# Two-head graph attention over chunks of edges with normalised node outputs

A Trainium2 kernel in raw Bass, and a series of changes to it. Each change is traced through the code, then its result is given.

The kernel walks 200000 edges in 49 chunks of 16 groups of 256. Pool gathers each chunk's source rows into `gat[c % 2]` (SP loads those of the final tile), SP loads edge features into `bt[c % 2]`, PE turns these and accumulates attention scores in `sT_ps`, and DVE adds rows and turned features into `edge[c % 2]`. DVE finds the score maxima with segmented scans and ACT takes the exponentials. PE then sums the weighted edges of each group over a window of 32 nodes in PSUM, and finished blocks of nodes are normalised while later chunks run. Counted semaphores order the engines; within DVE, `step` issues an instruction and then waits on its count, while `also` only counts it.

## The inputs

The reference program's inputs, by name, type and shape:

~~~text
x: float32 [12500, 64]
src: int32 [200000]
dst: int32 [200000]
edge_attr_64: float32 [200000, 64]
L0_gnn_W: float32 [64, 128]
L0_gnn_attn_l: float32 [2, 64]
L0_gnn_attn_r: float32 [2, 64]
L0_gnn_bn_gamma: float32 [64]
L0_gnn_bn_beta: float32 [64]
~~~

## The kernel

This version passes the check below. Parts that the changes do not touch are left out, as marked.

~~~python
import concourse.bass as bass
from concourse import mybir
from contextlib import ExitStack
N, E, F, H = 12500, 200000, 64, 2
P = 128
EPP = 2
GROUP = P * EPP
WIN = 32
CG = 16
CT = CG * EPP
NQ = 4
GQ, TQ = CG // NQ, CT // NQ
RAW = 2
LEAD = 5
CHUNK = CG * GROUP
OC = P // CG
NCH = -(-E // CHUNK)
NGR = -(-E // GROUP)
NGP = NCH * CG
RP = 112
RG = NGP // RP
assert RP * RG == NGP
FULL = E // GROUP
TAIL = E - FULL * GROUP
assert FULL + 1 == NGR
FH = F + H
NB4 = 4
NOG = -(-NCH // OC)
OWC = H * OC * NB4
EPAD = NGP * GROUP
NACC = N + WIN
NP_, NB = 125, 100
assert NP_ * NB == N
PS = (0, 112, 125)
EW_ROWS = 12512
F1 = F + 1
BIG = 1.0e37
NEG_SLOPE, LN_EPS, BN_EPS = 0.2, 1e-5, 1e-5
BP = 96
GT = 125
SROW = H + H * (F + 1)
assert E % GT == 0 and N % GT == 0
NR = 2
ZBL = NP_ * NR
NZ = N // ZBL
assert NZ * ZBL == N
LAG = 2
BN6 = 6
PRE = NZ - 6
NH = N // EPP
ROW_BUFS = 4
ROW_FIRST = NCH - 1
BATCH = 16
BATCHES = (3, 2)
ROW_SPAN, ROW_SHARE = 8, 5
COL_G = 12
COL_FIRST = NCH
COL_BUFS = 4
COL_BATCH = 32
COL_BATCHES = (6, 1)
COL_ROUND = sum(COL_BATCHES)
def col_tiles(c):
    if c < COL_FIRST:
        return []
    return [(j, COL_G) for j in range(1 if c % 4 == 1 or c == NCH - 1 else EPP)]
def cols_upto(c):
    return sum(len(col_tiles(i)) for i in range(c + 1))
def col_batches_upto(c):
    n = cols_upto(c) * P // COL_BATCH
    return n - n // COL_ROUND, n // COL_ROUND
def row_tiles(c):
    if c < ROW_FIRST:
        return []
    if c == NCH - 1:
        return [(0, NGR - 1 - c * CG)]
    m = c - ROW_FIRST
    return [(EPP - 1, CG - 1)] if (m + 1) * ROW_SHARE // ROW_SPAN > m * ROW_SHARE // ROW_SPAN else []
ROW_CHUNKS = [c for c in range(NCH) if row_tiles(c)]
def rows_of_tile(c, j, g):
    return min(P, E - (c * CG + g) * GROUP - j * P)
def rows_due(n):
    return sum(rows_of_tile(c, *row_tiles(c)[0]) for c in ROW_CHUNKS[n % ROW_BUFS:n + 1:ROW_BUFS])
ZIN = NZ - 1
def z_upto(c):
    return max(0, min(c - LAG + 1 + 2 * (c == NCH - 1), ZIN))
def gnn_kernel(nc, x, src, dst, ea, w_l, gb_l, src_l, src_q, src_c, dst_l, dst_pad, dst_n, dst_r, base_l, base_q, base_o, ea_t, out):
    f32, i32, u8 = mybir.dt.float32, mybir.dt.int32, mybir.dt.uint8
    ALU, ACT, AX = mybir.AluOpType, mybir.ActivationFunctionType, mybir.AxisListType
    def view(ap, dims, off=0):
        return bass.AP(ap.tensor, ap.offset + off, [list(ap.ap[0])] + [list(d) for d in dims])
    with ExitStack() as ctx:
        def sb(name, shape, dt=f32):
            return ctx.enter_context(nc.sbuf_tensor(name, shape, dt))
        def sem(name):
            return ctx.enter_context(nc.semaphore(name))
        h_tab = nc.dram_tensor("h_tab", (N, FH), f32, kind="Internal").ap()
        er_tab = nc.dram_tensor("er_tab", ((EW_ROWS + WIN) * H,), f32, kind="Internal").ap()
        hT_tab = nc.dram_tensor("hT_tab", (F, N), f32, kind="Internal").ap()
        state_tab = nc.dram_tensor("state_tab", (N, SROW), f32, kind="Internal").ap()
        acc = sb("acc", [P, H, NACC])
        accf = acc[:, :, :].rearrange("p h n -> p (h n)")
        GS, ES, BS = CT * FH, CT * F1, CG // 2 * GROUP
        XR = GS + ES + BS
# ... lines 104 to 110 left out
        Z_IN = NZ - 5
        HALF = F // H
        CP = P - HALF
# ... lines 114 to 149 left out
        sdif = sb("sdif", [R2, GROUP])
        pT = sb("pT", [R2, GROUP])
        drow_i = sb("drow_i", [R2, GROUP + 2], i32)
        pen = sb("pen", [R2, GROUP + 1])
        pen_first = sb("pen_first", [R2, GROUP])
        pen_last = sb("pen_last", [R2, GROUP])
        lanes = sb("lanes", [P, max(3 * GROUP, NGP)])
        scans = lanes[0:R2, 0:2 * GROUP]
        fw, bw = scans[:, 0:GROUP], scans[:, GROUP:2 * GROUP]
        mx = lanes[0:R2, 2 * GROUP:3 * GROUP]
        bases = lanes[BP:BP + 1, 0:NGP].bitcast(i32)
        TAILC, HEADC, CONNF, LINKF, CONNB, LINKB = range(6)
        ends = sb("ends", [R2, 6, R2])
        rows = sb("rows", [R2, 6, R2])
        tail_in = sb("tail_in", [1, H, CG + 1])
        head_in = sb("head_in", [1, H, CG + 1])
        carry = sb("carry", [R2, 2, R2])
        cin, cout = (carry[0:1, i, :].rearrange("p (h g) -> p h g", h=H) for i in range(2))
        cc = sb("cc", [R2, 2, R2])
# ... lines 169 to 180 left out
        BOTH, MU, AVG, DEV, VAR, STD, SCALE, SHIFT = (slice(a, b) for a, b in ((0, 2), (2, 3), (3, 4), (4, 5), (5, 6), (6, 7),
# ... lines 182 to 184 left out
        GW = GROUP + 1
# ... lines 186 to 214 left out
        CLEAR = [(taken[0], H * NACC), (0, NB * F), (NB * F, 2 * NB * F), (2 * NB * F, taken[0])]
# ... lines 216 to 233 left out
        pt = [ctx.enter_context(nc.psum_tensor(f"pt{i}", [P, 512], f32)) for i in range(2)]
        p_s = ctx.enter_context(nc.psum_tensor("p_s", [P, 512], f32))
        p_m = ctx.enter_context(nc.psum_tensor("p_m", [P, 512], f32))
        p_r = ctx.enter_context(nc.psum_tensor("p_r", [P, 512], f32))
        p_q = ctx.enter_context(nc.psum_tensor("p_q", [P, 512], f32))
        po = [ctx.enter_context(nc.psum_tensor(f"po{i}", [P, 512], f32)) for i in range(2)]
# ... lines 240 to 252 left out
        QS = [(0, 24), (24, 48), (48, 72), (72, 100)]
        TURN = [(0, 2)] + [(b, b + 4) for b in range(2, NZ, 4)]
        assert TURN[-1][1] == NZ
        AFF = [(0, 2), (2, 6), (6, 10), (10, 18), (18, 26), (26, 38), (38, NZ)]
        OUT = [(0, 2), (2, 6), (6, 14), (14, 22), (22, 30), (30, 38), (38, 46), (46, NZ)]
# ... lines 258 to 263 left out
        drw_in = sem("drw_in")
        bases_in = sem("bases_in")
        bt_in = [sem(f"bt_in{i}") for i in range(2)]
        near_in = sem("near_in")
        drow_in = sem("drow_in")
        gat_in = [[sem(f"gat_in{q}_{k}") for k in range(NQ)] for q in range(2)]
        htab_in = sem("htab_in")
        ertab_in = sem("ertab_in")
        offs_in = sem("offs_in")
        offs_ok = sem("offs_ok")
        rows_in = [sem(f"rows_in{i}") for i in range(ROW_BUFS)]
        coffs_in = sem("coffs_in")
        coffs_ok = sem("coffs_ok")
# ... lines 277 to 368 left out
        r_kept = sem("r_kept")
        def base_regs(c, g0, g1, which=mybir.EngineType.DVE):
            return list(nc.values_load_multi_w_load_instructions(
                bases[0:1, c * CG + g0:c * CG + g1], engines=[which], min_val=0, max_val=N,
                skip_runtime_bounds_check_because="bases was clamped to [0, N] when it was made")[1])
        def groups_in(c):
            return min(CG, NGR - c * CG)
# ... lines 376 to 379 left out
        def sum_home(c, g):
            if c < NCH - 1:
                return po[g // 8], (g % 8) * H * WIN
            return (po[0], po[1], pt[1], p_s)[g // 4], (g % 4) * H * WIN
        SUMS = 2 * (NCH - 1) + len(sums_of(NCH - 1))
        def tiles_of(c, k):
            return [(j, g) for g in range(k * GQ, (k + 1) * GQ) for j in range(EPP)
                    if (c * CG + g) * GROUP + j * P < E
                    and (j, g) not in row_tiles(c) + col_tiles(c)]
# ... lines 389 to 393 left out
        assert len(col_batches) <= COL_ROUND * (NCH - COL_FIRST)
        def col_regs(c, o0, o1, which):
            return nc.values_load_multi_w_load_instructions(
                coffs[c:c + 1, o0:o1], engines=[which], min_val=0, max_val=N - 1,
                skip_runtime_bounds_check_because="src and dst hold numbers of nodes")[1]
        h_bytes = h_tab.rearrange("n f -> (n f)").bitcast(u8)
        def gathers_upto(c, k):
            return sum(len(tiles_of(i, k)) for i in range(c % 2, c + 1, 2))
        def if_flag(eng, which):
            eng.wait_ge(flag_ok, 1)
            r = nc.values_load(flag, engines=[which], min_val=0, max_val=1)
            return eng.If(r != 0)
        def z_bank(b):
            return {NZ - 4: po[0], NZ - 3: pt[0], NZ - 1: po[0]}.get(b, p_q)
        assert z_upto(NCH - 2) == NZ - 4
        def z_turned(b):
            return z_bank(b)[:, NR * H * F1:NR * H * F1 + NP_]
        def z_seen(c):
            return list(range(z_upto(c - 2), z_upto(c - 1)))
        HT = [(i, min(i + 4, NB // EPP)) for i in range(0, NB // EPP, 4)]
        HT_OF = [[n for n, (i, _) in enumerate(HT) if b0 <= i * EPP < b1] for b0, b1 in QS]
# ... lines 415 to 419 left out
        def ht_bank(n):
            return view(pt[n % 2][:, :], [[NP_, 4], [1, NP_]])
        ENG = mybir.EngineType
# ... lines 423 to 425 left out
        def _(sp):
            sp.dma_start(srcI[:, 0:RAW], src_l[:, 0:RAW]).then_inc(src0_in, 16)
            sp.dma_start(srcI[:, RAW:NCH], src_l[:, RAW:NCH]).then_inc(src_in, 16)
            sp.dma_start(drw_i[0:RP], bass.AP(dst_pad.tensor, 1, [[GROUP, RP], [RP * GROUP, RG], [1, GW]])).then_inc(drw_in, 16)
            def load_bond(c):
                if c >= 2:
                    sp.wait_ge(bond_turned, NQ * (c - 1))
                    sp.wait_ge(bond_scored, c - 1)
                sp.dma_start(bt[c % 2], ea_t[c]).then_inc(bt_in[c % 2], 16)
# ... lines 435 to 442 left out
            sp.dma_start(bases[:, :], base_l.rearrange("(p e) -> p e", p=1)).then_inc(bases_in, 16)
            sp.dma_start(base_b, bass.AP(base_l.tensor, 0, [[0, P], [1, NGP]])).then_inc(base_in, 16)
            for a in range(CG // NB4):
                sp.dma_start(base_4[a * WIN:(a + 1) * WIN].rearrange("p c b -> p (c b)"),
                             bass.AP(base_q.tensor, a * NCH * NB4, [[0, WIN], [1, NCH * NB4]])).then_inc(base_in, 16)
            sp.dma_start(rel_i[:, :], dst_l[:, :]).then_inc(dst_in, 16)
            load_dst(0)
# ... lines 450 to 453 left out
            for n, (i0, i1) in enumerate(HT):
                sp.wait_ge(hT_ok, n + 1)
                for b in range(EPP):
                    sp.dma_start(hT_tab[:, b * NH + i0 * NP_:b * NH + i1 * NP_].rearrange("f (i p) -> f i p", p=NP_),
                                 hT(n)[b * F:(b + 1) * F, 0:i1 - i0, :]).then_inc(hT_out[n % 4], 16)
            sp.wait_ge(er_ok, 1)
            for p0, p1 in zip(PS, PS[1:]):
                sp.dma_start(er_tab[0:N * H].rearrange("(p b) -> p b", b=NB * H)[p0:p1],
                             er[p0:p1].rearrange("p b h -> p (b h)")).then_inc(ertab_in, 16)
            sp.dma_start(er_tab[N * H:(EW_ROWS + WIN) * H].rearrange("(p e) -> p e", p=1), zrow[:, :]).then_inc(ertab_in, 16)
            sp.wait_ge(hrow_ok, len(QS))
            for p0, p1 in zip(PS, PS[1:]):
                sp.dma_start(h_tab.rearrange("(p b) f -> p b f", b=NB)[p0:p1], hrow[p0:p1]).then_inc(htab_in, 16)
            batches = [(n, r0) for n, c in enumerate(ROW_CHUNKS) for r0 in range(0, rows_of_tile(c, *row_tiles(c)[0]), BATCH)]
            assert len(batches) <= sum(BATCHES) * (NCH - ROW_FIRST + 1)
            def load_rows(c, part):
                b0 = sum(BATCHES) * (c - ROW_FIRST + 1) + part * BATCHES[0]
                for n, r0 in batches[b0:b0 + BATCHES[part]]:
                    if n >= ROW_BUFS:
                        sp.wait_ge(e_ok, NQ * (ROW_CHUNKS[n - ROW_BUFS] + 1))
                    for p, r in enumerate(far_regs(ROW_CHUNKS[n], r0, r0 + BATCH), r0):
                        sp.dma_start(row_tile[p:p + 1, n % ROW_BUFS, :].bitcast(u8),
# ... lines 476 to 480 left out
            for i in range(4):
                sp.wait_ge(hT_out[i], 32 * len(HT[i::4]))
            for i in range(H):
                sp.dma_start(hT_cols[:, i, :], hT_tab[i * HALF:(i + 1) * HALF, :]).then_inc(cols_table_in, 16)
            sp.wait_ge(offs_ok, 1)
            sp.wait_ge(htab_in, 32)
# ... lines 487 to 493 left out
                if c >= ROW_FIRST - 1:
                    sp.wait_ge(p_turned, c)
                    load_rows(c, 1)
            sp.wait_ge(zT_ok, Z_IN)
            sp.dma_start(zT[F:P, 0:Z_IN, :], view(acc[0:F, 1, :], [[NP_, Z_IN], [1, NP_]])).then_inc(z_packed, 16)
            sp.wait_ge(sums_made, 2 * (NCH - 1))
            sp.wait_ge(elh_ok, NQ * NCH)
            for p0, p1 in zip(PS, PS[1:]):
                sp.dma_start(xres[p0:p1], x.rearrange("(p b r) f -> p b (r f)", p=NP_, r=NR)[p0:p1]).then_inc(xres_in, 16)
            sp.wait_ge(sums_added, SUMS)
            with if_flag(sp, ENG.SP):
                sp.wait_ge(q_init, 1)
                sp.dma_start(state_tab.rearrange("(p b) c -> p b c", p=GT), view(g_init, [[0, N // GT], [1, SROW]])
                             ).then_inc(q_cleared, 16)
                with sp.Fori(0, E // GT) as i:
                    sp.wait_ge(q_free, i + 1)
                    for t, sm, a in ((g_src, q_src, src), (g_dst, q_dst, dst)):
                        sp.dma_start(t, a[bass.ds(i * GT, GT)].rearrange("(p o) -> p o", o=1)).then_inc(sm, 16)
                    row = dst[bass.ds(i * GT, GT)]
                    sp.dma_start(g_row_i, row.rearrange("(o e) -> o e", o=1).broadcast_to([GT, GT])).then_inc(q_row, 16)
                    sp.dma_start(g_ea, ea[bass.ds(i * GT, GT), :]).then_inc(q_ea, 16)
                sp.wait_ge(q_free, E // GT + 1)
                with sp.Fori(0, N // GT) as b:
                    sp.wait_ge(q_state_turned, b + 1)
                    sp.dma_start(g_old, state_tab[bass.ds(b * GT, GT), :]).then_inc(q_state_in, 16)
            for i, (b0, b1) in enumerate(OUT):
                sp.wait_ge(y_ok, 1 + [t1 for _, t1 in TURN].index(b1))
                sp.dma_start(y_rows[0:PS[1], b0:b1], xres[0:PS[1], b0:b1]).then_inc(out_in, 16)
            sp.wait_ge(htab_in, 32)
            sp.wait_ge(out_in, 32 * len(OUT))
        @block.gpsimd
        def _(pool):
# ... lines 526 to 536 left out
            def keep_step(c, at):
                if c >= LEAD:
                    keep_step_late(c, at)
                elif c == RAW + 2:
                    if at == 7:
                        pool.wait_ge(sums_made, 2 * (c - 2))
                    elif at == 16:
                        pool.wait_ge(p_turned, c - 1)
                    elif at == 27:
                        pool.wait_ge(p_turned, c)
                elif c == RAW + 1:
                    if at == 4:
                        pool.wait_ge(scores_made, c - 2)
                    elif at == 11:
                        pool.wait_ge(p_turned, c - 2)
                    elif at == 19:
                        pool.wait_ge(sums_made, 2 * (c - 2))
                    elif at == 27:
                        pool.wait_ge(p_turned, c - 1)
                elif c == RAW:
                    if at == 15:
                        pool.wait_ge(own_turned, 1)
                    elif at == 22:
                        pool.wait_ge(er_added, 1)
                    elif at == 28:
                        pool.wait_ge(e_ok, NQ * RAW)
                elif c == RAW - 1 and 3 <= at <= 24 and at % 3 == 0:
                    pool.wait_ge(hT_ok, len(HT) - (25 - at) // 2)
            def keep_step_late(c, at):
                last = c == NCH - 1
                if at == 1:
                    pool.wait_ge(sums_made, 2 * (c - 1))
                elif at == (13 if last else 17):
                    pool.wait_ge(p_turned, c - (c == LEAD or last))
                elif last and at == 22:
                    pool.wait_ge(sums_made, 2 * c)
            def gather(c, k):
                q = c % 2
                if c >= 2:
                    pool.wait_ge(e_ok, NQ * (c - 2) + k + 1)
                for n, (j, g) in enumerate(tiles_of(c, k), EPP * GQ * k):
                    keep_step(c, n)
                    row = gat[q][:, j, g, 0:F] if c < RAW else gat[q][:, j, g, :]
                    pool.indirect_dma_start(out=row, out_offset=None, in_=x if c < RAW else h_tab,
                                            in_offset=bass.IndirectOffsetOnAxis(ap=srcI[:, c, j, g:g + 1], axis=0)
                                            ).then_inc(gat_in[q][k], 16)
            pool.wait_ge(src0_in, 16)
            for k in range(NQ):
                gather(0, k)
# ... lines 586 to 625 left out
        def _(act):
# ... lines 627 to 640 left out
            def evacuate(n):
                act.wait_ge(hT_made, n + 1)
                if n >= 4:
                    act.wait_ge(er_rounds, n - 3)
                    act.wait_ge(hT_out[n % 4], 32 * (n // 4))
                w = HT[n][1] - HT[n][0]
                nc.scalar.activation(hT(n)[:, 0:w, :], ht_bank(n)[:, 0:w, :], ACT.Copy).then_inc(hT_ok, 1)
# ... lines 648 to 651 left out
            def raw_squares(c):
                act.wait_ge(raw_centred, c + 1)
                nc.scalar.activation(prod, gat[c][:, :, :, 0:F], ACT.Square).then_inc(raw_squared, 1)
            def raw_roots(c):
                act.wait_ge(raw_var, c + 1)
                nc.scalar.activation(g_var, g_var, ACT.Sqrt).then_inc(raw_root, 1)
# ... lines 658 to 687 left out
            def z_keep(b, turned, kept):
                act.wait_ge(turned, b + 1)
                nc.scalar.activation(zT[:, b, :], z_turned(b), ACT.Copy).then_inc(kept, 1)
# ... lines 691 to 695 left out
            def load_cols(c):
                b0 = COL_ROUND * (c - COL_FIRST + 2)
                for cc, j, r0 in col_batches[b0:b0 + COL_BATCHES[0]]:
                    n = cols_upto(cc - 1) + j
                    if n >= COL_BUFS:
                        act.wait_ge(cols_read, n - COL_BUFS + 1)
                    for i, r in enumerate(col_regs(cc, j * P + r0, j * P + r0 + COL_BATCH, ENG.Activation), r0):
                        copied = nc.scalar.activation(view(cols[0:HALF, n % COL_BUFS, 0, i:i + 1], [[P, H]]),
                                                      view(acc[CP:P, 0, bass.ds(r, 1)], [[NACC, H]]), ACT.Copy)
                    copied.then_inc(cols_ok, 1)
            def chunk(c):
                if c == NCH - 1:
                    z_keep(NZ - 5, zT_made, zT_ok)
                if c == NCH - 1:
                    z_keep(NZ - 4, zT_made, zT_ok)
                act.wait_ge(open_diff, c + 1)
                if c:
                    act.wait_ge(open_all, c)
                nc.scalar.activation(fexp[:, :], fdif[:, :], ACT.Exp).then_inc(open_exp, 1)
                act.wait_ge(diff_ok, c + 1)
                if c:
                    act.wait_ge(p_turned, c)
                nc.scalar.activation(pT[:, :], sdif[:, :], ACT.Exp).then_inc(p_ok, 1)
                if c < NCH - 1:
                    for b in z_seen(c):
                        z_keep_halves(b)
                if COL_FIRST - 2 <= c < NCH - 2:
                    load_cols(c)
# ... lines 724 to 759 left out
        def _(pe):
            mm = nc.tensor.matmul
            def z_block(b, made, kept):
                before = [a for a in range(b) if z_bank(a) is z_bank(b)]
                if before:
                    pe.wait_ge(kept, before[-1] + 1)
                for r in range(NR):
                    for hd in range(H):
                        c0 = (r * H + hd) * F1
                        m = mm(z_bank(b)[0:NP_, c0:c0 + F1], view(acc[0:F1, hd, 0:1], [[NR, NP_]], b * ZBL + r),
                               wz[:, hd, :], start=True, stop=True)
                m.then_inc(made, 1)
# ... lines 772 to 800 left out
            def turn(c, k):
                n = NQ * c + k
                if k == 0:
                    pe.wait_ge(bt_in[c % 2], 16 * (c // 2 + 1))
                if n >= 2:
                    pe.wait_ge(e_ok, n - 1)
                if k == NQ - 1 and col_tiles(c):
                    pe.wait_ge(cols_ok, col_batches_upto(c)[0])
                    pe.wait_ge(cols_dve_ok, col_batches_upto(c)[1])
                for j in range(EPP):
                    for i in range(2):
                        at = (j * 2 + i) * P
                        m = nc.tensor.transpose(pt[n % 2][:, at:at + P], bt[c % 2][:, 2 * k + i, j * P:(j + 1) * P], ident[:, :])
                        if (j, GQ * k + 2 * i) in col_tiles(c):
                            for h in range(H):
                                m = mm(pt[n % 2][:, at + h * HALF:at + (h + 1) * HALF],
                                       cols[0:HALF, (cols_upto(c - 1) + j) % COL_BUFS, h, :], ident[0:HALF, 0:HALF],
                                       start=False, stop=True, skip_group_check=True)
                m.then_inc(bond_turned, 1)
            def bond_scores(c):
                if c:
                    pe.wait_ge(scores_ok, c)
                for i in range(CG // 2):
                    m = mm(sT_ps, wpair[:, i, :, :].rearrange("p h g -> p (h g)"), bt[c % 2][:, i, :],
                           start=(i == 0), stop=False, skip_group_check=True)
                m.then_inc(bond_scored, 1)
            def col_scores(c):
                for j, g in col_tiles(c):
                    for i in range(H):
                        m = mm(sT_ps[:, j * P:(j + 1) * P], col_w[0:HALF, i, :, :].rearrange("p h g -> p (h g)"),
                               cols[0:HALF, (cols_upto(c - 1) + j) % COL_BUFS, i, :], start=False, stop=False,
                               skip_group_check=True)
                    m.then_inc(cols_read, 1)
            def own_turn():
                pe.wait_ge(own_in, 16 * NOG)
# ... lines 836 to 843 left out
            def near_scores(c):
                pe.wait_ge(near_ok, c + 1)
                for b in range(NB4):
                    m = mm(sT_ps, er_st[:, b, :, :].rearrange("p h g -> p (h g)"), ohT[:, b, :], start=False, stop=False,
                           skip_group_check=True)
                m.then_inc(er_added, 1)
            def far_scores(c):
                pe.wait_ge(elh_ok, NQ * (c + 1))
                for j in range(EPP):
                    m = mm(sT_ps[:, j * P:(j + 1) * P], elh[:, c % 2, j, :, :].rearrange("p h g -> p (h g)"), ident[:, :],
                           start=False, stop=True, skip_group_check=True)
                m.then_inc(scores_made, 1)
            pe.wait_ge(hT_ok, len(HT))
            turn(0, 0)
            turn(0, 1)
# ... lines 859 to 870 left out
            def chunk(c):
                new_z = range(z_upto(c - 1), z_upto(c)) if c >= LAG else range(0)
                if c == NCH - 1:
                    pe.wait_ge(sums_added, 2 * c)
                    z_block(NZ - 4, z_made, zT_ok)
                    z_turn(NZ - 5, z_ok, zT_made)
                far_scores(c)
                for b in z_seen(c) if c < NCH - 1 else [NZ - 4]:
                    z_turn(b, z_ok, zT_made)
                if c == NCH - 1:
                    pe.wait_ge(e_ok, NQ * c + NQ - 1)
                    z_block(NZ - 3, z_made, zT_ok)
                    z_block(NZ - 2, z_made, zT_ok)
                if RAW <= c + 1 < NCH:
                    turn(c + 1, 0)
                    turn(c + 1, 1)
                    bond_scores(c + 1)
                pe.wait_ge(open_exp, c + 1)
                mm(fb_ps, ones[0:1, 0:F1], fexp[:, :], start=True, stop=True).then_inc(open_all, 1)
                pe.wait_ge(p_ok, c + 1)
                for j in range(EPP):
                    m = nc.tensor.transpose(p_e[:, :, j, :], pT[:, j * P:(j + 1) * P], ident[0:R2, 0:R2])
                m.then_inc(p_turned, 1)
                if RAW <= c + 1 < NCH:
                    turn(c + 1, 2)
                if c == NCH - 2:
                    for b in new_z:
                        pe.wait_ge(sums_added, 2 * c)
                        z_block(b, z_made, zT_ok)
                if c == NCH - 1:
                    z_turn(NZ - 3, z_ok, zT_made)
                    pe.wait_ge(zT_ok, NZ - 3)
                pe.wait_ge(e_ok, NQ * (c + 1))
                for i, (g0, g1) in enumerate(sums_of(c)):
                    if g0 == 0 or c == NCH - 1:
                        pe.wait_ge(scaled_ok, c + 1 + i)
                    if c and g0 % 8 == 0:
                        pe.wait_ge(sums_added, 2 * (c - 1) + g0 // 8 + 1)
                    for g in range(g0, g1):
                        bank, w0 = sum_home(c, g)
                        for j in range(EPP):
                            m = mm(bank[0:F1, w0:w0 + H * WIN], edge[c % 2][:, j, g, :],
                                   scaled[:, j * CG + g, :, :].rearrange("p h w -> p (h w)"),
                                   start=(j == 0), stop=(j == EPP - 1))
                    m.then_inc(sums_made, 1)
                if c + 1 < NCH:
                    if c + 1 < RAW:
                        bond_scores(c + 1)
                    near_scores(c + 1)
                if RAW <= c + 1 < NCH:
                    turn(c + 1, 3)
                    col_scores(c + 1)
                if c < NCH - 2:
                    for b in new_z:
                        pe.wait_ge(sums_added, 2 * c)
                        z_block(b, z_made, zT_ok)
# ... lines 927 to 961 left out
            for n, (b0, b1) in enumerate(TURN):
                pe.wait_ge(z_normed, 1 + [b0 < a1 for _, a1 in AFF].index(True))
                if n >= len(out_banks):
                    pe.wait_ge(y_ok, n - len(out_banks) + 1)
                for b in range(b0, b1):
                    m = nc.tensor.transpose(out_banks[n % len(out_banks)][0:NP_, (b - b0) * NR * F:(b - b0 + 1) * NR * F],
# ... lines 968 to 970 left out
        def _(dve):
            v = nc.vector
            done = [v_steps, 0]
            def step(ins):
                done[1] += 1
                ins.then_inc(done[0], 1)
                dve.wait_ge(done[0], done[1])
            def also(ins):
                done[1] += 1
                ins.then_inc(done[0], 1)
            def signal(s):
                dve.sem_inc(s, 1)
# ... lines 983 to 999 left out
            for q in range(2):
                step(v.memset(edge[q][:, :, :, F:F1], 1.0))
            def rows_of(c, k):
                q, g0, g1 = c % 2, GQ * k, GQ * (k + 1)
                if k < NQ - 1 or not row_tiles(c):
                    return [(gat[q][:, :, g0:g1, :], slice(0, EPP), g0, g1)]
                n = ROW_CHUNKS.index(c) % ROW_BUFS
                if c == NCH - 1:
                    g = row_tiles(c)[0][1]
                    return [(gat[q][:, :, g0:g, :], slice(0, EPP), g0, g),
                            (row_tile[:, n:n + 1, :].unsqueeze(2), slice(0, 1), g, g + 1)]
                return [(gat[q][:, 0:1, g0:g1, :], slice(0, 1), g0, g1),
                        (gat[q][:, 1:2, g0:g1 - 1, :], slice(1, 2), g0, g1 - 1),
                        (row_tile[:, n:n + 1, :].unsqueeze(2), slice(1, 2), g1 - 1, g1)]
            def make_e(c, k):
                q = c % 2
                dve.wait_ge(gat_in[q][k], 16 * gathers_upto(c, k))
                if k == NQ - 1 and row_tiles(c):
                    n = ROW_CHUNKS.index(c)
                    dve.wait_ge(rows_in[n % ROW_BUFS], 16 * rows_due(n))
                for rows_h, js, g0, g1 in rows_of(c, k):
                    copied = v.tensor_copy(elh[:, q, js, :, g0:g1], rows_h[:, :, :, F:FH].rearrange("p j g h -> p j h g"))
                copied.then_inc(elh_ok, 1)
                dve.wait_ge(bond_turned, NQ * c + k + 1)
                turned = pt[k % 2][:, :].rearrange("p (j g f) -> p j g f", j=EPP, g=GQ)
                for rows_h, js, g0, g1 in rows_of(c, k):
                    added = v.tensor_tensor(edge[q][:, js, g0:g1, 0:F], rows_h[:, :, :, 0:F],
                                            turned[:, js, g0 - GQ * k:g1 - GQ * k, :], ALU.add)
                added.then_inc(e_ok, 1)
                fresh = [jg for jg in col_tiles(c + 2) if jg not in col_tiles(c)] if k == NQ - 1 and c + 2 < NCH else []
                if fresh:
                    dve.wait_ge(e_ok, NQ * (c + 1))
                    dve.wait_ge(elh_ok, NQ * (c + 1))
                    for j, g in fresh:
                        step(v.memset(gat[q][:, j, g, :], 0.0))
            per_row = [[CG, EPP], [1, CG], [0, F]]
            def centred(c):
                h = gat[c][:, :, :, 0:F]
                for k in range(NQ):
                    dve.wait_ge(gat_in[c][k], 16 * gathers_upto(c, k))
                step(v.tensor_reduce(g_mean, h, AX.X, ALU.add))
                step(v.tensor_scalar(far_m, g_mean, 1.0 / F, None, ALU.mult))
# ... lines 1042 to 1052 left out
            def scored(c):
                h = gat[c][:, :, :, 0:F]
                for hd in range(H):
                    step(v.tensor_tensor(prod, h, view(wb_ps[:, hd * F:(hd + 1) * F], [[0, EPP], [0, CG], [1, F]]),
                                         ALU.mult))
                    step(v.tensor_reduce(gat[c][:, :, :, F + hd], prod, AX.X, ALU.add))
# ... lines 1059 to 1125 left out
            normalised(0)
            dve.wait_ge(er_rounds, len(HT))
            step(v.tensor_copy(er[0:NP_], view(p_s[0:NP_, :], [[2 * H, NB], [1, H]], H)))
            step(v.tensor_copy(hrow[0:NP_, :, F:FH], view(p_s[0:NP_, :], [[2 * H, NB], [1, H]])))
# ... lines 1130 to 1135 left out
            def penalties(c):
                dve.wait_ge(drow_in, 16 * (c + 1))
                step(v.tensor_copy(drow, drow_i[:, :]))
                v.tensor_tensor(pen[:, :], drow_i[:, 1:GROUP + 2], drow[:, 0:GROUP + 1], ALU.not_equal).then_inc(drow_free, 1)
                own = drow[:, 1:GROUP + 1]
                also(v.tensor_scalar(pen_first[:, :], own, drow[:, 1:2], -BIG, ALU.not_equal, ALU.mult))
# ... lines 1142 to 1148 left out
                step(v.tensor_copy(view(ends[:, CONNF, :], [[(CONNB - CONNF) * R2, 2], [1, 1]]), view(pen[:, :], [[GROUP, 2], [1, 1]])))
            def make_onehot(c):
                step(v.tensor_tensor(onehot[:, :, :], view(iota, [[0, CT], [1, WIN]]),
                                     view(rel[:, c], [[1, CT], [0, WIN]]), ALU.is_equal))
            def make_near(c):
                dve.wait_ge(near_in, 16 * (c + 1))
                also(v.tensor_tensor(ohT, ohT_i[:, :, :], view(tgt[:, c * NB4:(c + 1) * NB4], [[1, NB4], [0, GROUP]]),
                                     ALU.is_equal))
                v.tensor_tensor(er_st[:, :, :, :], view(er_all[:, :], [[1, NB4], [OC * NB4, H], [0, CG]], c // OC * OWC + c % OC * NB4),
                                view(own[:, :, :], [[CG, NB4], [0, H], [1, CG]]), ALU.mult).then_inc(near_ok, 1)
# ... lines 1159 to 1177 left out
            dve.wait_ge(own_turned, 1)
            whole = NCH // OC
            step(v.tensor_copy(er_all[:, 0:whole * OWC], po[0][:, 0:whole * OWC]))
            step(v.tensor_copy(view(er_all[:, :], [[OC * NB4, H], [1, NCH % OC * NB4]], whole * OWC),
                               view(po[0][:, :], [[OC * NB4, H], [1, NCH % OC * NB4]], whole * OWC)))
            make_near(0)
            scored(1)
            for k in range(NQ):
                make_e(1, k)
            dve.wait_ge(ident_ok, 1)
            step(v.tensor_tensor(fold[:, 0, :].rearrange("p (r f) -> p r f", r=NR), view(ident[:, :], [[0, NR], [1, F]]),
                                 view(ident[:, :], [[0, NR], [1, F]], F), ALU.add))
            step(v.tensor_scalar(fold[:, 0, :], fold[:, 0, :], 1.0 / NR, None, ALU.mult))
# ... lines 1191 to 1204 left out
            def z_block(b, made, read, turned):
                z = z_bank(b)[0:NP_, :]
                n, zb = zw[0:NP_], zn[0:NP_, b % 2]
                dve.wait_ge(made, b + 1)
                step(v.tensor_scalar(rden[0:NP_], view(z, [[H * F1, NR], [F1, H]], F), 1e-30, float(H), ALU.max, ALU.mult))
                step(v.reciprocal(rden[0:NP_], rden[0:NP_]))
                step(v.tensor_tensor(n, view(z, [[H * F1, NR], [F1, H], [1, F]]),
                                     view(rden[0:NP_, 0, :], [[H, NR], [1, H], [0, F]]), ALU.mult))
                if b >= 2:
                    dve.wait_ge(turned, b - 1)
                v.tensor_tensor(zb, n[:, :, 0, :], n[:, :, 1, :], ALU.add).then_inc(read, 1)
# ... lines 1216 to 1219 left out
            def z_stat_halves(b):
                dve.wait_ge(zT_ok, b + 1)
                at = b * BN6 + (3 if b >= PRE else 0)
                for r in range(NR):
                    also(v.bn_stats(stats[r * F:(r + 1) * F, at:at + BN6], acc[0:F, r, b * NP_:(b + 1) * NP_]))
            def pre_stats():
                dve.wait_ge(done[0], done[1])
                step(v.bn_aggr(raw_stats[:, :], stats[:, 0:PRE * BN6]))
                also(v.tensor_copy(pre[:, 1:2], raw_stats[:, 0:1]))
                also(v.tensor_scalar(pre[:, 2:3], raw_stats[:, 1:2], float(PRE * NP_), None, ALU.mult))
            last_base = []
            def load_cols(c, i):
                if c == COL_FIRST - 2:
                    dve.wait_ge(cols_table_in, 32)
                b0 = COL_ROUND * (c - COL_FIRST + 2) + COL_BATCHES[0] + i
                for cc, j, r0 in col_batches[b0:b0 + 1]:
                    n = cols_upto(cc - 1) + j
                    if n >= COL_BUFS:
                        dve.wait_ge(cols_read, n - COL_BUFS + 1)
                    for i, r in enumerate(col_regs(cc, j * P + r0, j * P + r0 + COL_BATCH, ENG.DVE), r0):
                        copied = v.tensor_copy(view(cols[0:HALF, n % COL_BUFS, 0, i:i + 1], [[P, H]]),
                                               view(acc[CP:P, 0, bass.ds(r, 1)], [[NACC, H]]))
                    copied.then_inc(cols_dve_ok, 1)
            def chunk(c):
                last = c == NCH - 1
                if last:
                    base = last_base
                    z_block(NZ - 4, z_made, z_ok, zT_made)
                    make_e(c, NQ - 2)
                    make_e(c, NQ - 1)
                else:
                    if c >= RAW:
                        make_e(c, NQ - 1)
                    for b in z_seen(c):
                        z_block(b, z_made, z_ok, zT_made)
                    make_onehot(c)
                    base = base_regs(c, 0, 4)
                dve.wait_ge(scores_made, c + 1)
                step(v.tensor_scalar(s_low[:, :], sT_ps, NEG_SLOPE, None, ALU.mult))
                v.tensor_tensor(sL, sT_ps, s_low[:, :], ALU.max).then_inc(scores_ok, 1)
                dve.wait_ge(scores_ok, c + 1)
                also(v.tensor_tensor_scan(fw, pen[:, 0:GROUP], sL, -BIG, ALU.add, ALU.max))
                step(v.tensor_tensor_scan(view(bw, [[-1, GROUP]], GROUP - 1), view(pen[:, :], [[-1, GROUP]], GROUP),
                                          view(sL, [[-1, GROUP]], GROUP - 1), -BIG, ALU.add, ALU.max))
                step(v.tensor_copy(view(ends[:, TAILC, :], [[(HEADC - TAILC) * R2, 2], [1, 1]]),
                                   view(scans[:, :], [[1, 2], [1, 1]], GROUP - 1)))
                step(v.transpose(rows[:, :, :].rearrange("p i r -> p (i r)"), ends[:, :, :].rearrange("p i r -> p (i r)")))
                def rw(i, hd):
                    return rows[0:1, i, hd * CG:(hd + 1) * CG]
                for hd in range(H):
                    also(v.tensor_tensor_scan(tail_in[:, hd, 1:CG + 1], rw(LINKF, hd), rw(TAILC, hd),
                                              tail_in[:, hd, 0:1], ALU.add, ALU.max))
                    (step if hd else also)(v.tensor_tensor_scan(view(head_in[:, hd, :], [[-1, CG]], CG - 1),
                                              view(rw(LINKB, hd), [[-1, CG]], CG - 1),
                                              view(rw(HEADC, hd), [[-1, CG]], CG - 1), -BIG, ALU.add, ALU.max))
                also(v.tensor_tensor(cin, tail_in[:, :, 0:CG],
                                     rows[0:1, CONNF, :].rearrange("p (h g) -> p h g", h=H), ALU.add))
                step(v.tensor_tensor(cout, head_in[:, :, 1:CG + 1],
                                     rows[0:1, CONNB, :].rearrange("p (h g) -> p h g", h=H), ALU.add))
                step(v.tensor_tensor(fmax[:, :, :], cin[:, :, 0:1], head_in[:, :, 0:1], ALU.max))
                step(v.tensor_tensor(fdif[:, :], cin[:, :, 0], fmax[:, :, 0], ALU.subtract))
                signal(open_diff)
                also(v.transpose(cc[:, :, :].rearrange("p i r -> p (i r)"), carry[:, :, :].rearrange("p i r -> p (i r)")))
                step(v.tensor_tensor(mx_ps, fw, bw, ALU.max))
                step(v.scalar_tensor_tensor(mx_ps, pen_first[:, :], cc[:, 0, 0:1], mx_ps, ALU.add, ALU.max))
                step(v.scalar_tensor_tensor(mx[:, :], pen_last[:, :], cc[:, 1, 0:1], mx_ps, ALU.add, ALU.max))
                v.tensor_tensor(sdif[:, :], sL, mx[:, :], ALU.subtract).then_inc(diff_ok, 1)
                if last:
                    z_block(NZ - 3, z_made, z_ok, zT_made)
                else:
                    also(v.tensor_copy(tail_in[:, :, 0:1], tail_in[:, :, CG:CG + 1]))
# ... lines 1291 to 1298 left out
                if last:
                    for g0, g1 in sums_of(c):
                        for j in range(EPP):
                            t0, n = j * CG + g0, g1 - g0
                            part_ok = v.tensor_tensor(scaled[:, t0:t0 + n, :, :], view(onehot[:, t0:t0 + n, :], [[WIN, n], [0, H], [1, WIN]]),
                                                      view(p_m[:, t0:t0 + 1], [[1, n], [CT, H], [0, WIN]]), ALU.mult)
                        part_ok.then_inc(scaled_ok, 1)
                    z_stat(NZ - 4, zT_ok)
                    z_stat(NZ - 3, zT_ok)
                else:
                    v.tensor_tensor(scaled[:, :, :, :], view(onehot[:, :, :], [[WIN, CT], [0, H], [1, WIN]]),
                                    view(p_m[:, 0:H * CT], [[1, CT], [CT, H], [0, WIN]]), ALU.mult).then_inc(scaled_ok, 1)
                    base += base_regs(c, 8, CG)
                if c + 1 < NCH:
                    make_near(c + 1)
                if c == NCH - 2:
                    dve.wait_ge(scaled_ok, c + 1)
                    make_onehot(c + 1)
                    z_block(NZ - 5, z_made, z_ok, zT_made)
                for b in z_seen(c) if not last else []:
                    z_stat_halves(b)
                if RAW <= c + 1 < NCH - 1:
                    make_e(c + 1, 1)
                if c + 1 < NCH:
                    penalties(c + 1)
                if c == 0:
                    dve.wait_ge(acc_zeroed, len(CLEAR))
                dve.wait_ge(open_all, c + 1)
                at = acc[0:F1, :, bass.ds(base[0], 1)]
# ... lines 1328 to 1359 left out
            for i in range(2):
                dve.wait_ge(hT_out[i], 32 * len(HT[i::4]))
            for c in range(NCH - 2):
                chunk(c)
# ... lines 1364 to 1366 left out
                def run(_):
                    dve.drain()
# ... lines 1369 to 1451 left out
_INS = ["x", "src", "dst", "edge_attr_64"]
def kernel(**inputs):
# ... lines 1454 to 1488 left out
    for name, given in [(n, inputs[n]) for n in _INS] + list(lay.items()):
        a = _np.ascontiguousarray(given)
        arrays[f"in_{name}"] = a
        args.append(nc.dram_tensor(f"in_{name}", a.shape, _mybir.dt.from_np(a.dtype), kind="ExternalInput").ap())
    args.append(nc.dram_tensor("out_0", (N, F), _mybir.dt.float32, kind="ExternalOutput").ap())
# ... lines 1494 to 1497 left out
~~~

## The check

Each version is built for the chip and then run in the instruction-level simulator with its race detector on. The run must end, and the outputs must be finite and agree with the reference within bounds. A version can fail by a data race (a PSUM bank conflict among them), a semaphore race, a deadlock, NaN or inf, wrong values, a read of memory that it has not written, or a refusal by the build. The simulator fills memory that was never written with NaN and refuses most reads of bytes that still belong to an earlier tile.

## Change 1, to the kernel above

~~~diff
--- before.py
+++ after.py
@@ -45,6 +45,7 @@
 NZ = N // ZBL
 assert NZ * ZBL == N
 LAG = 2
+PACE = (12, 16, 20, 24)
 BN6 = 6
 PRE = NZ - 6
 NH = N // EPP
@@ -267,6 +268,7 @@
         near_in = sem("near_in")
         drow_in = sem("drow_in")
         gat_in = [[sem(f"gat_in{q}_{k}") for k in range(NQ)] for q in range(2)]
+        gathers_issued = sem("gathers_issued")
         htab_in = sem("htab_in")
         ertab_in = sem("ertab_in")
         offs_in = sem("offs_in")
@@ -576,6 +578,8 @@
                     pool.wait_ge(e_ok, NQ * (c - 2) + k + 1)
                 for n, (j, g) in enumerate(tiles_of(c, k), EPP * GQ * k):
                     keep_step(c, n)
+                    if n in PACE and LEAD <= c - 1 < NCH - 2:
+                        pool.sem_inc(gathers_issued, 1)
                     row = gat[q][:, j, g, 0:F] if c < RAW else gat[q][:, j, g, :]
                     pool.indirect_dma_start(out=row, out_offset=None, in_=x if c < RAW else h_tab,
                                             in_offset=bass.IndirectOffsetOnAxis(ap=srcI[:, c, j, g:g + 1], axis=0)
@@ -884,7 +888,6 @@
                 if RAW <= c + 1 < NCH:
                     turn(c + 1, 0)
                     turn(c + 1, 1)
-                    bond_scores(c + 1)
                 pe.wait_ge(open_exp, c + 1)
                 mm(fb_ps, ones[0:1, 0:F1], fexp[:, :], start=True, stop=True).then_inc(open_all, 1)
                 pe.wait_ge(p_ok, c + 1)
@@ -907,6 +910,8 @@
                     if c and g0 % 8 == 0:
                         pe.wait_ge(sums_added, 2 * (c - 1) + g0 // 8 + 1)
                     for g in range(g0, g1):
+                        if g % GQ == 0 and LEAD <= c < NCH - 2:
+                            pe.wait_ge(gathers_issued, len(PACE) * (c - LEAD) + g // GQ + 1)
                         bank, w0 = sum_home(c, g)
                         for j in range(EPP):
                             m = mm(bank[0:F1, w0:w0 + H * WIN], edge[c % 2][:, j, g, :],
@@ -914,8 +919,7 @@
                                    start=(j == 0), stop=(j == EPP - 1))
                     m.then_inc(sums_made, 1)
                 if c + 1 < NCH:
-                    if c + 1 < RAW:
-                        bond_scores(c + 1)
+                    bond_scores(c + 1)
                     near_scores(c + 1)
                 if RAW <= c + 1 < NCH:
                     turn(c + 1, 3)
~~~

The change makes PE wait, through a new semaphore `gathers_issued` that Pool raises at the `PACE` positions, inside the sums loop, and places every `bond_scores(c + 1)` after that loop. Two things are to be checked: whether Pool can reach each awaited `gathers_issued` count without the sums PE is holding back, and whether `bond_scores` opens `sT_ps` after its last reader and before `near_scores` adds to it.

Pool increments in chunks 6 to 47. Every quarter there holds 8 tiles, so `n` meets 12, 16, 20 and 24 once each. PE, in chunk `c` from 5 to 46, awaits `4 * (c - 5) + 1` to `4 * (c - 5) + 4`, the four made in Pool's chunk `c + 1`. Up to position 24 Pool needs `e_ok` at `4 * (c - 1) + 4`, `sums_made` at `2 * c` and `p_turned` at `c + 1`. PE has awaited `e_ok` at `4 * (c + 1)`, and has issued the sums of chunk `c - 1` and the transposes raising `p_turned`, before its loop. No held sum is needed, and one engine makes all the increments.

`bond_scores(c + 1)` waits for `scores_ok` at `c + 1`, raised by the instruction writing `sL`, the second of two that read `sT_ps`; it follows `far_scores(c)`, already issued. Its first matmul has `start=True`. `near_scores(c + 1)` and, in the next chunk, `far_scores(c + 1)` use `start=False`. The Trainium skill ("TensorE: Matmul & The Clock Gate") has matmuls complete in program order, so both add to opened sums.

Verdict: it passes the check.

Result: the version passed the check.

## Change 2, to the kernel above

This one passes the check and is taken as given; a later change starts from it.

~~~diff
--- before.py
+++ after.py
@@ -153,13 +153,16 @@
         pen = sb("pen", [R2, GROUP + 1])
         pen_first = sb("pen_first", [R2, GROUP])
         pen_last = sb("pen_last", [R2, GROUP])
-        lanes = sb("lanes", [P, max(3 * GROUP, NGP)])
-        scans = lanes[0:R2, 0:2 * GROUP]
-        fw, bw = scans[:, 0:GROUP], scans[:, GROUP:2 * GROUP]
-        mx = lanes[0:R2, 2 * GROUP:3 * GROUP]
+        TAILC, CONNF, LINKF, CONNB, LINKB, HEADC = range(6)
+        ENDS0 = GROUP
+        HEAD0 = ENDS0 + HEADC * R2
+        MX0 = HEAD0 + GROUP
+        lanes = sb("lanes", [P, max(MX0 + GROUP, NGP)])
+        fw = lanes[0:R2, ENDS0 - GROUP + 1:ENDS0 + 1]
+        bw = lanes[0:R2, HEAD0:HEAD0 + GROUP]
+        mx = lanes[0:R2, MX0:MX0 + GROUP]
+        ends = lanes[0:R2, ENDS0:ENDS0 + 6 * R2].rearrange("p (i r) -> p i r", i=6)
         bases = lanes[BP:BP + 1, 0:NGP].bitcast(i32)
-        TAILC, HEADC, CONNF, LINKF, CONNB, LINKB = range(6)
-        ends = sb("ends", [R2, 6, R2])
         rows = sb("rows", [R2, 6, R2])
         tail_in = sb("tail_in", [1, H, CG + 1])
         head_in = sb("head_in", [1, H, CG + 1])
@@ -397,6 +400,8 @@
                 coffs[c:c + 1, o0:o1], engines=[which], min_val=0, max_val=N - 1,
                 skip_runtime_bounds_check_because="src and dst hold numbers of nodes")[1]
         h_bytes = h_tab.rearrange("n f -> (n f)").bitcast(u8)
+        def scores_copied(c):
+            return c < RAW or c == NCH - 1
         def gathers_upto(c, k):
             return sum(len(tiles_of(i, k)) for i in range(c % 2, c + 1, 2))
         def if_flag(eng, which):
@@ -497,7 +502,7 @@
             sp.wait_ge(zT_ok, Z_IN)
             sp.dma_start(zT[F:P, 0:Z_IN, :], view(acc[0:F, 1, :], [[NP_, Z_IN], [1, NP_]])).then_inc(z_packed, 16)
             sp.wait_ge(sums_made, 2 * (NCH - 1))
-            sp.wait_ge(elh_ok, NQ * NCH)
+            sp.wait_ge(elh_ok, NQ * (RAW + 1))
             for p0, p1 in zip(PS, PS[1:]):
                 sp.dma_start(xres[p0:p1], x.rearrange("(p b r) f -> p b (r f)", p=NP_, r=NR)[p0:p1]).then_inc(xres_in, 16)
             sp.wait_ge(sums_added, SUMS)
@@ -1258,11 +1263,9 @@
                 step(v.tensor_scalar(s_low[:, :], sT_ps, NEG_SLOPE, None, ALU.mult))
                 v.tensor_tensor(sL, sT_ps, s_low[:, :], ALU.max).then_inc(scores_ok, 1)
                 dve.wait_ge(scores_ok, c + 1)
-                also(v.tensor_tensor_scan(fw, pen[:, 0:GROUP], sL, -BIG, ALU.add, ALU.max))
+                step(v.tensor_tensor_scan(fw, pen[:, 0:GROUP], sL, -BIG, ALU.add, ALU.max))
                 step(v.tensor_tensor_scan(view(bw, [[-1, GROUP]], GROUP - 1), view(pen[:, :], [[-1, GROUP]], GROUP),
-                                          view(sL, [[-1, GROUP]], GROUP - 1), -BIG, ALU.add, ALU.max))
-                step(v.tensor_copy(view(ends[:, TAILC, :], [[(HEADC - TAILC) * R2, 2], [1, 1]]),
-                                   view(scans[:, :], [[1, 2], [1, 1]], GROUP - 1)))
+                                          view(fw, [[-1, GROUP]], GROUP - 1), -BIG, ALU.add, ALU.max))
                 step(v.transpose(rows[:, :, :].rearrange("p i r -> p (i r)"), ends[:, :, :].rearrange("p i r -> p (i r)")))
                 def rw(i, hd):
                     return rows[0:1, i, hd * CG:(hd + 1) * CG]
@@ -1276,12 +1279,11 @@
                                      rows[0:1, CONNF, :].rearrange("p (h g) -> p h g", h=H), ALU.add))
                 step(v.tensor_tensor(cout, head_in[:, :, 1:CG + 1],
                                      rows[0:1, CONNB, :].rearrange("p (h g) -> p h g", h=H), ALU.add))
+                also(v.transpose(cc[:, :, :].rearrange("p i r -> p (i r)"), carry[:, :, :].rearrange("p i r -> p (i r)")))
                 step(v.tensor_tensor(fmax[:, :, :], cin[:, :, 0:1], head_in[:, :, 0:1], ALU.max))
                 step(v.tensor_tensor(fdif[:, :], cin[:, :, 0], fmax[:, :, 0], ALU.subtract))
                 signal(open_diff)
-                also(v.transpose(cc[:, :, :].rearrange("p i r -> p (i r)"), carry[:, :, :].rearrange("p i r -> p (i r)")))
-                step(v.tensor_tensor(mx_ps, fw, bw, ALU.max))
-                step(v.scalar_tensor_tensor(mx_ps, pen_first[:, :], cc[:, 0, 0:1], mx_ps, ALU.add, ALU.max))
+                step(v.scalar_tensor_tensor(mx_ps, pen_first[:, :], cc[:, 0, 0:1], bw, ALU.add, ALU.max))
                 step(v.scalar_tensor_tensor(mx[:, :], pen_last[:, :], cc[:, 1, 0:1], mx_ps, ALU.add, ALU.max))
                 v.tensor_tensor(sdif[:, :], sL, mx[:, :], ALU.subtract).then_inc(diff_ok, 1)
                 if last:
~~~

## Change 3, on top of change 1

This one passes the check and is taken as given; a later change starts from it.

~~~diff
--- before.py
+++ after.py
@@ -1185,6 +1185,9 @@
             step(v.tensor_copy(view(er_all[:, :], [[OC * NB4, H], [1, NCH % OC * NB4]], whole * OWC),
                                view(po[0][:, :], [[OC * NB4, H], [1, NCH % OC * NB4]], whole * OWC)))
             make_near(0)
+            for i in range(2):
+                dve.wait_ge(hT_out[i], 32 * len(HT[i::4]))
+            make_onehot(0)
             scored(1)
             for k in range(NQ):
                 make_e(1, k)
@@ -1232,18 +1235,6 @@
                 also(v.tensor_copy(pre[:, 1:2], raw_stats[:, 0:1]))
                 also(v.tensor_scalar(pre[:, 2:3], raw_stats[:, 1:2], float(PRE * NP_), None, ALU.mult))
             last_base = []
-            def load_cols(c, i):
-                if c == COL_FIRST - 2:
-                    dve.wait_ge(cols_table_in, 32)
-                b0 = COL_ROUND * (c - COL_FIRST + 2) + COL_BATCHES[0] + i
-                for cc, j, r0 in col_batches[b0:b0 + 1]:
-                    n = cols_upto(cc - 1) + j
-                    if n >= COL_BUFS:
-                        dve.wait_ge(cols_read, n - COL_BUFS + 1)
-                    for i, r in enumerate(col_regs(cc, j * P + r0, j * P + r0 + COL_BATCH, ENG.DVE), r0):
-                        copied = v.tensor_copy(view(cols[0:HALF, n % COL_BUFS, 0, i:i + 1], [[P, H]]),
-                                               view(acc[CP:P, 0, bass.ds(r, 1)], [[NACC, H]]))
-                    copied.then_inc(cols_dve_ok, 1)
             def chunk(c):
                 last = c == NCH - 1
                 if last:
@@ -1256,7 +1247,6 @@
                         make_e(c, NQ - 1)
                     for b in z_seen(c):
                         z_block(b, z_made, z_ok, zT_made)
-                    make_onehot(c)
                     base = base_regs(c, 0, 4)
                 dve.wait_ge(scores_made, c + 1)
                 step(v.tensor_scalar(s_low[:, :], sT_ps, NEG_SLOPE, None, ALU.mult))
@@ -1314,10 +1304,10 @@
                                     view(p_m[:, 0:H * CT], [[1, CT], [CT, H], [0, WIN]]), ALU.mult).then_inc(scaled_ok, 1)
                     base += base_regs(c, 8, CG)
                 if c + 1 < NCH:
+                    dve.wait_ge(scaled_ok, c + 1)
+                    make_onehot(c + 1)
                     make_near(c + 1)
                 if c == NCH - 2:
-                    dve.wait_ge(scaled_ok, c + 1)
-                    make_onehot(c + 1)
                     z_block(NZ - 5, z_made, z_ok, zT_made)
                 for b in z_seen(c) if not last else []:
                     z_stat_halves(b)
~~~

## Change 4, on top of change 2

~~~diff
--- before.py
+++ after.py
@@ -400,8 +400,6 @@
                 coffs[c:c + 1, o0:o1], engines=[which], min_val=0, max_val=N - 1,
                 skip_runtime_bounds_check_because="src and dst hold numbers of nodes")[1]
         h_bytes = h_tab.rearrange("n f -> (n f)").bitcast(u8)
-        def scores_copied(c):
-            return c < RAW or c == NCH - 1
         def gathers_upto(c, k):
             return sum(len(tiles_of(i, k)) for i in range(c % 2, c + 1, 2))
         def if_flag(eng, which):
@@ -502,7 +500,7 @@
             sp.wait_ge(zT_ok, Z_IN)
             sp.dma_start(zT[F:P, 0:Z_IN, :], view(acc[0:F, 1, :], [[NP_, Z_IN], [1, NP_]])).then_inc(z_packed, 16)
             sp.wait_ge(sums_made, 2 * (NCH - 1))
-            sp.wait_ge(elh_ok, NQ * (RAW + 1))
+            sp.wait_ge(elh_ok, 2 * NCH)
             for p0, p1 in zip(PS, PS[1:]):
                 sp.dma_start(xres[p0:p1], x.rearrange("(p b r) f -> p b (r f)", p=NP_, r=NR)[p0:p1]).then_inc(xres_in, 16)
             sp.wait_ge(sums_added, SUMS)
@@ -579,6 +577,7 @@
                 q = c % 2
                 if c >= 2:
                     pool.wait_ge(e_ok, NQ * (c - 2) + k + 1)
+                    pool.wait_ge(elh_ok, 2 * (c - 2) + (2 if k == NQ - 1 else 1))
                 for n, (j, g) in enumerate(tiles_of(c, k), EPP * GQ * k):
                     keep_step(c, n)
                     row = gat[q][:, j, g, 0:F] if c < RAW else gat[q][:, j, g, :]
@@ -853,7 +852,7 @@
                            skip_group_check=True)
                 m.then_inc(er_added, 1)
             def far_scores(c):
-                pe.wait_ge(elh_ok, NQ * (c + 1))
+                pe.wait_ge(elh_ok, 2 * (c + 1))
                 for j in range(EPP):
                     m = mm(sT_ps[:, j * P:(j + 1) * P], elh[:, c % 2, j, :, :].rearrange("p h g -> p (h g)"), ident[:, :],
                            start=False, stop=True, skip_group_check=True)
@@ -1016,15 +1015,21 @@
                 return [(gat[q][:, 0:1, g0:g1, :], slice(0, 1), g0, g1),
                         (gat[q][:, 1:2, g0:g1 - 1, :], slice(1, 2), g0, g1 - 1),
                         (row_tile[:, n:n + 1, :].unsqueeze(2), slice(1, 2), g1 - 1, g1)]
+            g_joined = (NQ - 1) * GQ
             def make_e(c, k):
                 q = c % 2
                 dve.wait_ge(gat_in[q][k], 16 * gathers_upto(c, k))
                 if k == NQ - 1 and row_tiles(c):
                     n = ROW_CHUNKS.index(c)
                     dve.wait_ge(rows_in[n % ROW_BUFS], 16 * rows_due(n))
-                for rows_h, js, g0, g1 in rows_of(c, k):
-                    copied = v.tensor_copy(elh[:, q, js, :, g0:g1], rows_h[:, :, :, F:FH].rearrange("p j g h -> p j h g"))
-                copied.then_inc(elh_ok, 1)
+                if k == NQ - 2:
+                    v.tensor_copy(elh[:, q, :, :, 0:g_joined], gat[q][:, :, 0:g_joined, F:FH].rearrange("p j g h -> p j h g")
+                                  ).then_inc(elh_ok, 1)
+                elif k == NQ - 1:
+                    for rows_h, js, g0, g1 in rows_of(c, k):
+                        copied = v.tensor_copy(elh[:, q, js, :, g0:g1],
+                                               rows_h[:, :, :, F:FH].rearrange("p j g h -> p j h g"))
+                    copied.then_inc(elh_ok, 1)
                 dve.wait_ge(bond_turned, NQ * c + k + 1)
                 turned = pt[k % 2][:, :].rearrange("p (j g f) -> p j g f", j=EPP, g=GQ)
                 for rows_h, js, g0, g1 in rows_of(c, k):
@@ -1034,7 +1039,7 @@
                 fresh = [jg for jg in col_tiles(c + 2) if jg not in col_tiles(c)] if k == NQ - 1 and c + 2 < NCH else []
                 if fresh:
                     dve.wait_ge(e_ok, NQ * (c + 1))
-                    dve.wait_ge(elh_ok, NQ * (c + 1))
+                    dve.wait_ge(elh_ok, 2 * (c + 1))
                     for j, g in fresh:
                         step(v.memset(gat[q][:, j, g, :], 0.0))
             per_row = [[CG, EPP], [1, CG], [0, F]]
@@ -1279,10 +1284,10 @@
                                      rows[0:1, CONNF, :].rearrange("p (h g) -> p h g", h=H), ALU.add))
                 step(v.tensor_tensor(cout, head_in[:, :, 1:CG + 1],
                                      rows[0:1, CONNB, :].rearrange("p (h g) -> p h g", h=H), ALU.add))
-                also(v.transpose(cc[:, :, :].rearrange("p i r -> p (i r)"), carry[:, :, :].rearrange("p i r -> p (i r)")))
                 step(v.tensor_tensor(fmax[:, :, :], cin[:, :, 0:1], head_in[:, :, 0:1], ALU.max))
                 step(v.tensor_tensor(fdif[:, :], cin[:, :, 0], fmax[:, :, 0], ALU.subtract))
                 signal(open_diff)
+                also(v.transpose(cc[:, :, :].rearrange("p i r -> p (i r)"), carry[:, :, :].rearrange("p i r -> p (i r)")))
                 step(v.scalar_tensor_tensor(mx_ps, pen_first[:, :], cc[:, 0, 0:1], bw, ALU.add, ALU.max))
                 step(v.scalar_tensor_tensor(mx[:, :], pen_last[:, :], cc[:, 1, 0:1], mx_ps, ALU.add, ALU.max))
                 v.tensor_tensor(sdif[:, :], sL, mx[:, :], ALU.subtract).then_inc(diff_ok, 1)
~~~

The change joins the first three `elh` copies of a chunk into one, renumbers the `elh_ok` waits, adds one in `gather`, and issues the `cc` transpose after `signal(open_diff)`. Two things are to be checked: whether every `elh_ok` target matches two increments per chunk and protects `gat` until it is copied, and whether `cc` is complete when the first `scalar_tensor_tensor` reads it.

`make_e` now raises `elh_ok` at `k == NQ - 2` and at `k == NQ - 1`: two per chunk. The joined copy covers groups 0 to 11, quarters 0 to 2. `gather(c, k)` waits for `2 * (c - 2) + 1` for those quarters and for `2 * (c - 2) + 2` for quarter 3, each time the copy that reads its part of `gat`; `e_ok` still covers the add. `far_scores` at `2 * (c + 1)` and the `xres` load at `2 * NCH`, 98, match the totals. This place holds.

For `cc`, `step` on `fdif` has awaited `v_steps` up to the subtract. `signal(open_diff)` only increments a semaphore. `also(v.transpose(cc...` then raises `done[1]` by one and issues without a wait. The very next instruction is the `scalar_tensor_tensor` with `pen_first`, reading `cc[:, 0, 0:1]`. Its `step` issues first and waits afterwards, so DVE's last completed wait is one count short of the transpose. Queue order does not make a read after a write on the Vector engine safe; in chunk 0 already, `cc` is read unordered with its write.

Verdict: it fails with a data race.

Result: the version failed with a data race.

~~~text
RaceCondition: Single-core race (core 0)
READ(cc) without proper synchronization with prior op WRITE(cc) which is DVE instruction #163, but this READ is only synchronized with DVE instructions through #162.
Prior Instruction I-12202 : DVE StreamTranspose out=[dt.float32@cc_set:[[64, 32], [1, 64]]] in=[dt.float32@carry_set:[[64, 32], [1, 64]]]  update:S[v_steps]++1
Current Instruction I-12203 : DVE TensorScalarPtr out=[dt.float32@p_r_set+256:[[512, 32], [1, 256]]] in=[dt.float32@pen_first_set:[[256, 32], [1, 256]], dt.float32@cc_set:[[64, 32], [1, 1]], dt.float32@lanes_set+416:[[928, 32], [1, 256]]] op0=AluOpType.add reverse0=False op1=AluOpType.max reverse1=False apply_transpose=False is_tensor_scalar_addr=False is_scalar_tensor_tensor=True is_tensor_tensor_scan=False negate_second_output=False  update:S[v_steps]++1
~~~

## Change 5, on top of change 3

~~~diff
--- before.py
+++ after.py
@@ -45,7 +45,6 @@
 NZ = N // ZBL
 assert NZ * ZBL == N
 LAG = 2
-PACE = (12, 16, 20, 24)
 BN6 = 6
 PRE = NZ - 6
 NH = N // EPP
@@ -268,7 +267,6 @@
         near_in = sem("near_in")
         drow_in = sem("drow_in")
         gat_in = [[sem(f"gat_in{q}_{k}") for k in range(NQ)] for q in range(2)]
-        gathers_issued = sem("gathers_issued")
         htab_in = sem("htab_in")
         ertab_in = sem("ertab_in")
         offs_in = sem("offs_in")
@@ -578,8 +576,6 @@
                     pool.wait_ge(e_ok, NQ * (c - 2) + k + 1)
                 for n, (j, g) in enumerate(tiles_of(c, k), EPP * GQ * k):
                     keep_step(c, n)
-                    if n in PACE and LEAD <= c - 1 < NCH - 2:
-                        pool.sem_inc(gathers_issued, 1)
                     row = gat[q][:, j, g, 0:F] if c < RAW else gat[q][:, j, g, :]
                     pool.indirect_dma_start(out=row, out_offset=None, in_=x if c < RAW else h_tab,
                                             in_offset=bass.IndirectOffsetOnAxis(ap=srcI[:, c, j, g:g + 1], axis=0)
@@ -910,8 +906,6 @@
                     if c and g0 % 8 == 0:
                         pe.wait_ge(sums_added, 2 * (c - 1) + g0 // 8 + 1)
                     for g in range(g0, g1):
-                        if g % GQ == 0 and LEAD <= c < NCH - 2:
-                            pe.wait_ge(gathers_issued, len(PACE) * (c - LEAD) + g // GQ + 1)
                         bank, w0 = sum_home(c, g)
                         for j in range(EPP):
                             m = mm(bank[0:F1, w0:w0 + H * WIN], edge[c % 2][:, j, g, :],
~~~

The change removes `PACE`, the semaphore `gathers_issued`, Pool's increments of it and PE's waits on it in the sums loop. Two things are to be checked: whether the remaining `e_ok` and `keep_step` waits alone order each gather into `gat` after the readers of the earlier chunk, and whether the sums matmuls keep every wait they need on `edge`, `scaled` and their PSUM banks.

`gather(c, k)` writes quarter `k` of `gat[c % 2]`. In `make_e(c - 2, k)` DVE copies the score columns into `elh` and then adds the rows into `edge`; the add raises `e_ok` to `4 * (c - 2) + k + 1`, and the copy lies ahead of it in a strict FIFO queue. `pool.wait_ge(e_ok, NQ * (c - 2) + k + 1)` stands before the quarter's first gather. The removed semaphore was raised by Pool and awaited by PE, so it held PE behind Pool and never held a gather behind a reader. `keep_step` remains in the same loop.

The sums of chunk `c` still wait for `e_ok` at `4 * (c + 1)`, all four quarters of `edge`; for `scaled_ok` at `c + 1` when `g0 == 0`; and for `sums_added` at `2 * (c - 1) + g0 // 8 + 1`, which frees `po[g // 8]`. `make_e(c + 2, k)` overwrites `edge[c % 2]` only after `bond_turned` from `turn(c + 2, k)`, which PE issues in chunk `c + 1`, behind these sums. PE's matmuls complete in program order, so the second place holds too.

Verdict: it passes the check.

Result: the version passed the check.
